# Keeping the tensor engine busy between the routing phase and the expert units while the last pair's rows are scattered

A Trainium2 kernel in raw Bass, reviewed for correctness before it was run.

## The reference

~~~python
import numpy as np
import jax
import jax.numpy as jnp
def _softmax(x, axis=-1):
    return jax.nn.softmax(x, axis=axis)
def _gelu(x):
    return jax.nn.gelu(x, approximate=True)
def _silu(x):
    return jax.nn.silu(x)
def _sigmoid(x):
    return jax.nn.sigmoid(x)
def _layernorm(x, axis=-1, eps=1e-05):
    m = jnp.mean(x, axis=axis, keepdims=True)
    v = jnp.var(x, axis=axis, keepdims=True)
    return (x - m) / jnp.sqrt(v + eps)
def _scatter_add(tgt, idx, src, axis=0):
    return tgt.at[idx].add(src)
def _segment_sum(src, seg, n):
    return jax.ops.segment_sum(src, seg, n)
kernel_name = 'mk_adj_ffn_d1_adj_r2_e8e964'
def setup_inputs(seed: int=0):
    np.random.seed(seed)
    _w = jnp.asarray
    def _rec_inputs():
        import jax
        import jax.numpy as jnp
        _gk = jax.random.key(seed)
        x = -0.0002928 + 1 * jax.random.normal(jax.random.fold_in(_gk, 1), (32, 256, 128), jnp.float32)
        _a = jax.random.bernoulli(jax.random.fold_in(_gk, 2), 0.0625, (32, 256, 256))
        _af = _a.astype(jnp.float32)
        adj = _af
        _nm = jnp.ones((32, 256), dtype=bool)
        nodemask = jnp.where(_nm, 1.0, 0.0).astype(jnp.float32)
        return (x, adj, nodemask)
    x, adj, nodemask = _rec_inputs()
    def _L0_gnn_setup():
        import jax, jax.numpy as jnp
        import numpy as np
        B, N, IN_DIM, OUT_DIM = (8, 1024, 128, 128)
        EDGE_P = 0.02
        MASK_P = 0.9
        key = jax.random.key(seed)
        ks = jax.random.split(key, 8)
        x = jax.random.normal(ks[0], (B, N, IN_DIM), dtype=jnp.float32)
        adj = (jax.random.uniform(ks[1], (B, N, N)) < EDGE_P).astype(jnp.float32)
        mask = (jax.random.uniform(ks[2], (B, N)) < MASK_P).astype(jnp.float32)
        lim1 = 1.0 / np.sqrt(IN_DIM)
        W = jax.random.uniform(ks[3], (OUT_DIM, IN_DIM), minval=-lim1, maxval=lim1, dtype=jnp.float32)
        b = jax.random.uniform(ks[4], (OUT_DIM,), minval=-lim1, maxval=lim1, dtype=jnp.float32)
        lim2 = 1.0 / np.sqrt(2 * OUT_DIM)
        a1 = jax.random.uniform(ks[5], (OUT_DIM,), minval=-lim2, maxval=lim2, dtype=jnp.float32)
        a2 = jax.random.uniform(ks[6], (OUT_DIM,), minval=-lim2, maxval=lim2, dtype=jnp.float32)
        att_b = jax.random.uniform(ks[7], (), minval=-lim2, maxval=lim2, dtype=jnp.float32)
        return {'x': x, 'adj': adj, 'mask': mask, 'W': W, 'b': b, 'a1': a1, 'a2': a2, 'att_b': att_b}
    _L0_gnn_all = _L0_gnn_setup()
    _L0_gnn_in = {k: v for k, v in _L0_gnn_all.items() if k in ('W', 'b', 'a1', 'a2', 'att_b')}
    del _L0_gnn_all
    def _L0_ffn_setup():
        import jax, jax.numpy as jnp
        import numpy as np
        B, S, H, F, E, K = (8, 2048, 128, 256, 16, 2)
        EPS = 1e-05
        key = jax.random.key(seed)
        ks = jax.random.split(key, 9)
        sc = 0.02
        return {'x': jax.random.normal(ks[0], (B, S, H), dtype=jnp.float32), 'gate_w': jax.random.normal(ks[1], (H, E), dtype=jnp.float32) * sc, 'gate_b': jnp.zeros((E,), dtype=jnp.float32), 'w1': jax.random.normal(ks[2], (E, H, F), dtype=jnp.float32) * sc, 'b1': jnp.zeros((E, F), dtype=jnp.float32), 'w2': jax.random.normal(ks[3], (E, F, H), dtype=jnp.float32) * sc, 'b2': jnp.zeros((E, H), dtype=jnp.float32), 'gamma': jnp.ones((H,), dtype=jnp.float32), 'beta': jnp.zeros((H,), dtype=jnp.float32)}
    _L0_ffn_all = _L0_ffn_setup()
    _L0_ffn_in = {k: v for k, v in _L0_ffn_all.items() if k in ('gate_w', 'gate_b', 'w1', 'b1', 'w2', 'b2', 'gamma', 'beta')}
    del _L0_ffn_all
    return {'x': x, 'adj': adj, 'nodemask': nodemask, 'L0_gnn_W': _L0_gnn_in['W'], 'L0_gnn_b': _L0_gnn_in['b'], 'L0_gnn_a1': _L0_gnn_in['a1'], 'L0_gnn_a2': _L0_gnn_in['a2'], 'L0_gnn_att_b': _L0_gnn_in['att_b'], 'L0_ffn_gate_w': _L0_ffn_in['gate_w'], 'L0_ffn_gate_b': _L0_ffn_in['gate_b'], 'L0_ffn_w1': _L0_ffn_in['w1'], 'L0_ffn_b1': _L0_ffn_in['b1'], 'L0_ffn_w2': _L0_ffn_in['w2'], 'L0_ffn_b2': _L0_ffn_in['b2'], 'L0_ffn_gamma': _L0_ffn_in['gamma'], 'L0_ffn_beta': _L0_ffn_in['beta']}
def reference(x, adj, nodemask, L0_gnn_W, L0_gnn_b, L0_gnn_a1, L0_gnn_a2, L0_gnn_att_b, L0_ffn_gate_w, L0_ffn_gate_b, L0_ffn_w1, L0_ffn_b1, L0_ffn_w2, L0_ffn_b2, L0_ffn_gamma, L0_ffn_beta):
    import jax
    import jax.numpy as jnp
    def _L0_gnn_ref(x, adj, mask, W, b, a1, a2, att_b):
        import jax, jax.numpy as jnp
        import numpy as np
        B, N, IN_DIM, OUT_DIM = (8, 1024, 128, 128)
        EDGE_P = 0.02
        MASK_P = 0.9
        h = jnp.einsum('bni,di->bnd', x, W) + b
        s1 = h @ a1
        s2 = h @ a2
        logits = s1[:, :, None] + s2[:, None, :] + att_b
        att = jax.nn.sigmoid(logits) * adj
        att = att * mask[:, :, None] * mask[:, None, :]
        att = att / (jnp.sum(att, axis=-1, keepdims=True) + 1e-08)
        h_new = jnp.einsum('bij,bjd->bid', att, h)
        return h_new * mask[:, :, None]
    def _L0_ffn_ref(x, gate_w, gate_b, w1, b1, w2, b2, gamma, beta):
        import jax, jax.numpy as jnp
        import numpy as np
        B, S, H, F, E, K = (8, 2048, 128, 256, 16, 2)
        EPS = 1e-05
        gate_logits = x @ gate_w + gate_b
        topk_vals, topk_idx = jax.lax.top_k(gate_logits, K)
        topk_w = jax.nn.softmax(topk_vals, axis=-1)
        h = jax.nn.relu(jnp.einsum('bsh,ehf->bsef', x, w1) + b1)
        expert_out = jnp.einsum('bsef,efh->bseh', h, w2) + b2
        sel = jnp.take_along_axis(expert_out, topk_idx[:, :, :, None], axis=2)
        moe = jnp.sum(topk_w[..., None] * sel, axis=2)
        y = x + moe
        mu = jnp.mean(y, axis=-1, keepdims=True)
        var = jnp.var(y, axis=-1, keepdims=True)
        return (y - mu) / jnp.sqrt(var + EPS) * gamma + beta
    x = x + _L0_gnn_ref(_layernorm(x, axis=-1), adj, nodemask, L0_gnn_W, L0_gnn_b, L0_gnn_a1, L0_gnn_a2, L0_gnn_att_b)
    x = x + _L0_ffn_ref(_layernorm(x, axis=-1), L0_ffn_gate_w, L0_ffn_gate_b, L0_ffn_w1, L0_ffn_b1, L0_ffn_w2, L0_ffn_b2, L0_ffn_gamma, L0_ffn_beta)
    return x
_drawn_inputs = setup_inputs
def setup_inputs(seed=0):
    import zlib
    import numpy as np
    out = dict(_drawn_inputs(seed))
    spreads = {'L0_ffn_gate_b': (0.0, 0.1),
     'L0_ffn_b1': (0.0, 0.8),
     'L0_ffn_b2': (0.0, 0.1),
     'L0_ffn_gamma': (1.0, 0.2),
     'L0_ffn_beta': (0.0, 0.1)}
    factors = {'L0_gnn_a1': 8.0, 'L0_ffn_w1': 3.647, 'L0_ffn_w2': 2.863}
    for name, (base, spread) in spreads.items():
        noise = np.random.default_rng([zlib.crc32(name.encode()), seed]).standard_normal(out[name].shape)
        drawn = base * np.exp(spread * noise) if base else spread * noise
        out[name] = jnp.asarray(drawn.astype(out[name].dtype))
    for name, factor in factors.items():
        out[name] = (out[name] * factor).astype(out[name].dtype)
    return out
~~~

## The kernel before

This version passed the check below.

Parts that the change does not touch are left out, as marked.

~~~python
from contextlib import ExitStack
import concourse.bass as bass
from concourse import mybir
F32 = mybir.dt.float32
BF16 = mybir.dt.bfloat16
I32 = mybir.dt.int32
U32 = mybir.dt.uint32
ALU = mybir.AluOpType
ACT = mybir.ActivationFunctionType
AX = mybir.AxisListType.X
P = 128
D = 128
GRAPHS, NODES = 32, 256
TPG = NODES // P
PAIRS = GRAPHS // 2
RSQRT_BITS = 0x5F3759DF
GUESS_BITS = RSQRT_BITS - (1 << 30) - (1 << 22)
TPP = 2 * TPG
TILES = GRAPHS * TPG
TOKENS = GRAPHS * NODES
XCHUNKS = ((0, 4), (4, 8)) + tuple((lo, lo + 8) for lo in range(8, TILES, 8))
EARLY_X = 3
TPX = max(hi - lo for lo, hi in XCHUNKS)
EXPERTS, HID, TOPK = 16, 256, 2
assert EXPERTS == PAIRS
FC = HID // P
BT = 256
TPB = BT // P
ITEMS = TOKENS * TOPK
FULL = (ITEMS - EXPERTS * (BT - 1)) // BT + 1
TAILS = (ITEMS - FULL * BT) // P + EXPERTS - 1
UNITS = FULL + TAILS
AHEAD = FULL - TAILS
LEAD = 2
ORDER = (tuple(FULL + i for i in range(LEAD)) + tuple(range(AHEAD + LEAD))
         + tuple(b for i in range(LEAD, TAILS) for b in (AHEAD + i, FULL + i)))
assert sorted(ORDER) == list(range(UNITS))
IN_RING = 11
RING = 4
OUT_RING = 8
CAP = TOKENS + P
PAD_ROW = EXPERTS * CAP
RES, TO, WEIGHT = D, 2 * D, 2 * D + 1
RW = 2 * D + 2
HA = D + 2
W2_AT = TPG * HA
GT = 4
GROUPS = TILES // GT
CRING = 4
GOT_RING = 6
STORE_LAG = 3
CBANKS = 4
POOL_X = 5
XROWS = 3
SCATTERS = TPP * TOPK
EPS = 1e-5
# ... lines 57 to 62 left out
def valid(pair):
    return not isinstance(pair, int) or 0 <= pair < PAIRS
def build(nc, x, adj, nodemask, gnn_w, gnn_cols, gnn_row, gate_w, gate_b, w1, w2, b1, b2, gamma, beta, out):
    ctx = ExitStack()
    with ctx:
        def sb(name, shape, dt=F32):
            return ctx.enter_context(nc.sbuf_tensor(name, shape, dt))
        def sem(name):
            return ctx.enter_context(nc.semaphore(name))
        sorted_x = nc.dram_tensor("sorted_x", (PAD_ROW + P, RW), F32, kind="Internal").ap()
        b2_even = nc.dram_tensor("b2_even", (EXPERTS, D), F32, kind="Internal").ap()
        token_y = nc.dram_tensor("token_y", (TOKENS * TOPK, D), F32, kind="Internal").ap()
        ident_aug = sb("ident_aug", [P, HA])
        ident = ident_aug[:, 0:P]
        before = sb("before", [P, P], BF16)
        ones = sb("ones", [P, P], BF16)
# ... lines 79 to 127 left out
        lead = sb("lead", [P, TPP])
        xrow = sb("xrow", [P, XROWS, TOPK, TPP, RW])
        xn2 = sb("xn2", [P, TPP, D])
        xn2T = sb("xn2T", [P, TPP * P])
# ... lines 132 to 137 left out
        picked = sb("picked", [P, TPP, TOPK, EXPERTS])
        rows = sb("rows", [P, XROWS, TPP, TOPK], I32)
        cnt_i = sb("cnt_i", [P, 2, EXPERTS], I32)
        held = sb("held", [P, EXPERTS])
# ... lines 142 to 151 left out
        xb = sb("xb", [P, IN_RING, TPB, RW])
        w2_sb = sb("w2_sb", [P, EXPERTS, FC * D])
        w1_sb = sb("w1_sb", [P, IN_RING, HID])
        b1_sb = sb("b1_sb", [P, FC, EXPERTS])
# ... lines 156 to 168 left out
        psum = ctx.enter_context(nc.psum_tensor("psum", [P, 8, 512], F32))
# ... lines 170 to 176 left out
        sums_v = psum[:, CBANKS + 2, 0:CRING * GT].rearrange("p (q t) -> p q t", t=GT)
        hold_ps = psum[:, CBANKS + 3, :]
        weights_in, consts_in, late_in = sem("weights_in"), sem("consts_in"), sem("late_in")
        w2_in = [sem(f"w2_in{p}") for p in range(2)]
# ... lines 181 to 187 left out
        xT_done, xT_copied = sem("xT_done"), sem("xT_copied")
        adjT_g, h_g, s1_done, h_sb_g, sig_g, att_g = (
            sem("adjT_g"), sem("h_g"), sem("s1_done"), sem("h_sb_g"), sem("sig_g"), sem("att_g"))
        agg_g, xmid_done = sem("agg_g"), sem("xmid_done")
        rstd2_done, xn2_done, xrow_done = sem("rstd2_done"), sem("xn2_done"), sem("xrow_done")
        x_kept = sem("x_kept")
        x2T_done, x2T_copied, gate_done = sem("x2T_done"), sem("x2T_copied"), sem("gate_done")
        chosen_done, rank_done, ranks_used, rows_done = (
            sem("chosen_done"), sem("rank_done"), sem("ranks_used"), sem("rows_done"))
        scattered = [sem(f"scattered{p}") for p in range(XROWS)]
        fill_done, table_cols, table_ps, table_done, filled = (
            sem("fill_done"), sem("table_cols"), sem("table_ps"), sem("table_done"), sem("filled"))
# ... lines 200 to 209 left out
        pool_passed, dve_passed, sp_passed = sem("pool_passed"), sem("dve_passed"), sem("sp_passed")
        def free_after(i):
            return 16 * SCATTERS * (i // XROWS)
        x_v = x.rearrange("g (p t) c -> p g (t c)", t=TPG)
        out_v = out.rearrange("g (p t) c -> p g (t c)", t=TPG)
# ... lines 215 to 226 left out
        def _(sp):
# ... lines 228 to 254 left out
            sp.dma_start(b2_even, b2_less).then_inc(b2_kept, 16)
            with sp.Fori(1, PAIRS // 2) as j:
                for s in range(2):
                    load_w2(2 * j + s, s)
                    load_adj(2 * j + s - 1)
            load_adj(PAIRS - 1)
            sp.dma_start(b1_sb[:, :, :], b1).then_inc(b1_in, 16)
            sp.wait_ge(b2_kept, 16)
# ... lines 263 to 278 left out
            sp.wait_ge(filled, 16 * (EXPERTS + 1))
            for slot in range(XROWS):
                sp.wait_ge(scattered[slot], 16 * SCATTERS * len(range(slot, PAIRS, XROWS)))
            sp.sem_inc(sp_passed, 1)
            for u in range(UNITS):
# ... lines 284 to 298 left out
        def _(pool):
# ... lines 300 to 309 left out
            pool.wait_ge(pool_step, 3)
            g.affine_select(out=ident[:, :], in_=ident[:, :], compare_op=ALU.not_equal, fill=1.0, base=0,
                            pattern=[[-1, P]], channel_multiplier=1).then_inc(const_done, 1)
            g.affine_select(out=before[:, :], in_=before[:, :], compare_op=ALU.is_gt, fill=0.0, base=0,
                            pattern=[[1, P]], channel_multiplier=-1).then_inc(const_done, 1)
            for dst, pattern, base, by_partition in (
# ... lines 316 to 319 left out
                g.iota(dst, pattern=pattern, base=base, channel_multiplier=by_partition,
                       allow_small_or_imprecise_dtypes=True).then_inc(const_done, 1)
            def clear_residuals(slot):
                g.memset(xrow[:, slot, 1, :, RES:RES + D], 0.0).then_inc(res_clear, 1)
# ... lines 324 to 333 left out
            def scatter(slot):
                for t in range(TPP):
                    for k in range(TOPK):
                        pool.indirect_dma_start(
                            sorted_x, bass.IndirectOffsetOnAxis(ap=rows[:, slot, t, k:k + 1], axis=0),
                            xrow[:, slot, k, t, :], None).then_inc(scattered[slot], 16)
            def turn(i, slot):
                pool.wait_ge(xrow_done, i + 1)
# ... lines 342 to 344 left out
            for c in range(POOL_X):
                rstd1_of(c)
                if c < XROWS:
                    clear_residuals(c)
            for i in range(PAIRS):
                turn(i, i % XROWS)
            def send(u):
                q, h = u % IN_RING, u % OUT_RING
# ... lines 353 to 367 left out
        def _(act):
# ... lines 369 to 387 left out
            def keep(i):
                slot = i % XROWS
                act.wait_ge(res_clear, min(i + 1, XROWS))
                if i >= XROWS:
                    act.wait_ge(scattered[slot], free_after(i))
                act.copy(xrow[:, slot, :, :, TO].bitcast(I32), result_row[:, :, bass.ds(i * TPP, TPP)])
                act.copy(xrow[:, slot, 1, :, 0:D], xn2[:, :, :])
                act.copy(xrow[:, slot, 0, :, 0:2 * D].rearrange("p t (a c) -> p t a c", c=D),
                         xn2[:, :, None, :].broadcast_to([P, TPP, 2, D])).then_inc(x_kept, 1)
            def weigh(i):
                slot = i % XROWS
                act.wait_ge(chosen_done, i + 1)
                for k in range(TOPK):
# ... lines 401 to 407 left out
            def keep_h(i, p, slot):
# ... lines 409 to 411 left out
                act.copy(h_sb[:, slot, p, :, :], h_v)
                act.copy(w2_sb[:, bass.ds(i, 1), p * D:(p + 1) * D].rearrange("p a c -> p (a c)"), h_ps[:, W2_AT:W2_AT + D]
                         ).then_inc(h_sb_g, 1)
            def sigmoids(i, p, slot):
                if p == 0:
                    act.wait_ge(s1_done, i + 1)
                act.wait_ge(h_sb_g, 2 * i + p + 1)
                if begun(i):
                    act.wait_ge(att_g, 2 * i + p - 1)
# ... lines 421 to 481 left out
            norm2(1)
            for m in range(3, PAIRS + 2):
                turn(m)
            act.wait_ge(fill_done, 1)
# ... lines 486 to 536 left out
        def _(dve):
# ... lines 538 to 543 left out
            def setup_weights():
# ... lines 545 to 552 left out
                v.tensor_copy(ident_aug[:, D + 1:D + 2], vec[:, 1:2]).then_inc(setup_dve, 1)
                v.tensor_scalar(centre, ident[:, :], -1.0 / D, None, ALU.add).then_inc(setup_dve, 1)
                step(v.tensor_copy(count[:, :], first_row[:, :]))
            def setup_projection():
# ... lines 557 to 570 left out
            def setup_gate():
                dve.wait_ge(late_in, 16 * 5)
                n = step(v.tensor_tensor(gate_aug[:, 0, :], gate_w_sb[:, :], gate_last[:, :], ALU.subtract))
                dve.wait_ge(dve_step, n)
                v.scalar_tensor_tensor(out=gate_aug[:, 1, :], in0=gate_b_bc[:, :], scalar=ident[:, D - 1:D],
                                       in1=gate_aug[:, 0, :], op0=ALU.mult, op1=ALU.add).then_inc(gate_ready, 1)
            def stats_of(c):
# ... lines 578 to 607 left out
            def place(i, n):
                slot = i % XROWS
                if i >= XROWS:
                    dve.wait_ge(scattered[slot], free_after(i))
                dve.wait_ge(dve_step, n)
                with nc.allow_low_precision(reason="whole numbers below 2**24 are summed in float32, then stored as int32"):
# ... lines 614 to 766 left out
            rstd1_of(5)
            for m in range(4, PAIRS + 1):
                turn(m)
                if m in (6, 7):
                    stats_of(m + 1)
                if m == 8:
                    rstd1_of(7)
            route_and_place(PAIRS - 1)
            dve.wait_ge(dve_step, steps[0])
            v.tensor_copy(fill_row[:, :], count[:, :]).then_inc(fill_done, 1)
# ... lines 777 to 829 left out
            dve.wait_ge(dve_step, n)
            n = step(v.tensor_scalar(blk[:, :, 1], blk[:, :, 4], -float(PAD_ROW), float(PAD_ROW), ALU.mult, ALU.add))
            dve.wait_ge(dve_step, n)
            step(v.tensor_tensor(entry[:, :, 0], blk[:, :, 3], blk[:, :, 1], ALU.add))
            n = step(v.tensor_scalar(blk[:, 0, 0:1], iota_p[:, :], float(FULL), None, ALU.is_ge))
            dve.wait_ge(dve_step, n)
            n = step(v.tensor_tensor(blk[:, 0, 1:3], entry[:, 1, :], entry[:, 0, :], ALU.subtract))
            dve.wait_ge(dve_step, n)
            v.scalar_tensor_tensor(out=blk[:, 1, 0:2], in0=blk[:, 0, 1:3], scalar=blk[:, 0, 0:1], in1=entry[:, 0, :],
                                   op0=ALU.mult, op1=ALU.add).then_inc(table_cols, 1)
            dve.wait_ge(table_ps, 1)
            v.tensor_copy(tab[:, :], psum[0:1, 0, 0:2 * P]).then_inc(table_done, 1)
            def unit_x(u):
                n = tiles_of(u) * P
                dve.wait_ge(xbT_ps_done, u + 1)
                if u >= RING:
                    dve.wait_ge(l1_done, u - RING + 1)
                v.tensor_copy(xbT[:, u % RING, 0:n], psum[:, u % 2, 0:n]).then_inc(xbT_done, 1)
            def unit_y(u):
                q, h, n = u % IN_RING, u % OUT_RING, tiles_of(u)
                e = bass.ds(dve.value_load(tab[0:1, P + ORDER[u]:P + ORDER[u] + 1], min_val=0, max_val=EXPERTS - 1), 1)
                if u >= OUT_RING:
                    dve.wait_ge(yb_out[h], 16 * sent(u - OUT_RING, OUT_RING))
                dve.wait_ge(l2_done, u + 1)
                s = step(v.tensor_tensor(
                    yb[:, h, 0:n, :], psum[:, 4 + u % 2, 0:n * D].rearrange("p (t c) -> p t c", c=D),
                    b2_bc[:, e, :].broadcast_to([P, n, D]), ALU.add))
                dve.wait_ge(dve_step, s)
                for t in range(n):
                    last = v.scalar_tensor_tensor(out=yb[:, h, t, :], in0=yb[:, h, t, :],
                                                  scalar=xb[:, q, t, WEIGHT:WEIGHT + 1],
                                                  in1=xb[:, q, t, RES:RES + D], op0=ALU.mult, op1=ALU.add)
                last.then_inc(yb_done, 1)
            def add_beta(k):
                tiles = xmid[:, bass.ds(k * GT, GT), :]
                v.tensor_tensor(tiles, tiles, beta_bc[:, None, :].broadcast_to([P, GT, D]), ALU.add)
            dve.wait_ge(table_done, 1)
            dve.wait_ge(b2_in, 16)
            for u in range(UNITS + 2):
                if u == 2:
                    unit_y(0)
                if u < UNITS:
                    unit_x(u)
                if u >= 3:
                    unit_y(u - 2)
                if u % 3 == 2 and u // 3 < GROUPS:
                    add_beta(u // 3)
            def scale(g):
                q = g % CRING
                dve.wait_ge(std_done, g + 1)
                n = step(v.reciprocal(rs3[:, q, 1, :], rs3[:, q, 0, :]))
                dve.wait_ge(dve_step, n)
                if g >= CRING:
                    dve.wait_ge(res_out[q], 16 * (g // CRING))
                for t in range(GT):
                    last = v.scalar_tensor_tensor(out=z[:, q, t, :], in0=psum[:, g % CBANKS, t * D:(t + 1) * D],
                                                  scalar=rs3[:, q, 1, t:t + 1], in1=gamma_bc[:, :], op0=ALU.mult, op1=ALU.mult)
                last.then_inc(z_done, 1)
            for g in range(GROUPS):
                scale(g)
        @block.tensor
        def _(pe):
            mm, tr = nc.tensor.matmul, nc.tensor.transpose
            pe.wait_ge(const_done, 14)
            pe.wait_ge(setup_dve, 8)
            mm(psum[0:1, 3, 0:1], vec[:, 2:3], vec[:, 3:4], start=True, stop=True).then_inc(setup_pe, 1)
            mm(psum[:, 2, 0:P], w_less[:, :], a1_bc[:, :], start=True, stop=True)
            pe.wait_ge(consts_in, 16)
            for t in range(TPG):
                last = tr(psum[:, 1, t * GRAPHS:(t + 1) * GRAPHS], mask_rows[:, :].rearrange("g (p t) -> g p t", t=TPG)[:, :, t],
                          ident[0:GRAPHS, 0:GRAPHS])
            last.then_inc(setup_pe, 1)
            mm(psum[:, 0, 0:HA], w_less[:, :], ident_aug[:, :], start=True, stop=False)
            pe.wait_ge(setup_dve, 9)
            mm(psum[:, 0, 0:HA], e_last[:, :], h_bias[:, :], start=False, stop=True).then_inc(setup_pe, 1)
            pe.wait_ge(setup_dve, 11)
            def centre_b2():
                pe.wait_ge(b2_raw_in, 16)
                mm(psum[0:EXPERTS, 7, 0:D], b2_raw, centre, start=True, stop=True).then_inc(setup_pe, 1)
            def transpose_x(i):
                pe.wait_ge(xn_done, i + 1)
                if i:
                    pe.wait_ge(xT_copied, i)
                if begun(i, 4):
                    pe.wait_ge(x2T_copied, i - 3)
                for t in range(TPP):
                    last = tr(xT_ps[:, t * P:(t + 1) * P], xn[:, t, :], ident[:, :])
                last.then_inc(xT_done, 1)
            def transpose_adj(i):
                for p in range(2):
                    pe.wait_ge(adj_in_s[p], 16 * (i + 1))
                    if begun(i):
                        pe.wait_ge(att_g, 2 * i + p - 1)
                    for jt in range(TPG):
                        for it in range(TPG):
                            last = tr(adjT_ps[:, p, jt * NODES + it * P:jt * NODES + (it + 1) * P],
                                      adj_in[:, p, it, :].rearrange("p (j u) -> p j u", u=TPG)[:, :, jt], ident[:, :])
                    last.then_inc(adjT_g, 1)
            def project(i, p, slot):
                if p == 0:
                    pe.wait_ge(xT_copied, i + 1)
                if begun(i) or p:
                    pe.wait_ge(h_sb_g, 2 * i + p)
                for t in range(TPG):
                    c = (p * TPG + t) * P
                    mm(h_v[:, t, :], xnT[:, c:c + P], w_aug[:, :], start=True, stop=True)
                if p == 0:
                    pe.wait_ge(w2_in[slot], 16 * ((i - slot) // 2 + 1))
                mm(h_ps[:, W2_AT:W2_AT + D], w2_raw[:, slot, p * P:(p + 1) * P], centre, start=True, stop=True).then_inc(h_g, 1)
            def project_s1(i):
                if begun(i):
                    pe.wait_ge(sig_g, 2 * i)
                mm(s1_ps, u1_bc[:, :], xnT[:, :], start=True, stop=True).then_inc(s1_done, 1)
            def aggregate(i, slot):
                if begun(i):
                    pe.wait_ge(xmid_done, i)
                for p in range(2):
                    pe.wait_ge(h_sb_g, 2 * i + p + 1)
                    pe.wait_ge(att_g, 2 * i + p + 1)
                    for it in range(TPG):
                        for jt in range(TPG):
                            last = mm(agg_v[:, p, it, :], att[:, p, jt, it * P:(it + 1) * P], h_sb[:, slot, p, jt, 0:D + 1],
                                      start=(jt == 0), stop=(jt == TPG - 1))
                    last.then_inc(agg_g, 1)
            def transpose_x2(i, fronts):
                pe.wait_ge(xn2_done, i + 1)
                pe.wait_ge(xT_copied, fronts)
                for t in range(TPP):
                    last = tr(xT_ps[:, t * P:(t + 1) * P], xn2[:, t, :], ident[:, :])
                last.then_inc(x2T_done, 1)
            def gate(i):
                if not begun(i):
                    pe.wait_ge(gate_ready, 1)
                pe.wait_ge(x2T_copied, i + 1)
                if begun(i):
                    pe.wait_ge(ranks_used, i)
                for t in range(TPP):
                    last = mm(gate_v[:, t, :], xn2T[:, t * P:(t + 1) * P], gate_aug[:, 1, :], start=True, stop=True)
                last.then_inc(gate_done, 1)
            def rank(i):
                pe.wait_ge(chosen_done, i + 1)
                for t in range(TPP):
                    for s in range(t):
                        mm(rank_v[:, t, :], ones[:, :], chosen[:, s, :], start=(s == 0), stop=False)
                    mm(rank_v[:, t, :], before[:, :], chosen[:, t, :], start=(t == 0), stop=True)
                for t in range(TPP):
                    last = mm(total_v, ones[:, :], chosen[:, t, :], start=(t == 0), stop=(t == TPP - 1))
                last.then_inc(rank_done, 1)
            def turn(m):
                slot = m % 2
                if valid(m + 1):
                    project(m + 1, 0, 1 - slot)
                if valid(m):
                    transpose_adj(m)
                if valid(m - 2):
                    transpose_x2(m - 2, min(m + 2, PAIRS))
                if valid(m + 1):
                    project_s1(m + 1)
                    project(m + 1, 1, 1 - slot)
                if valid(m - 2):
                    gate(m - 2)
                if valid(m + 2):
                    transpose_x(m + 2)
                if valid(m):
                    aggregate(m, slot)
                if valid(m - 2):
                    rank(m - 2)
            transpose_x(0)
            transpose_adj(0)
            project(0, 0, 0)
            project_s1(0)
            project(0, 1, 0)
            transpose_x(1)
            centre_b2()
            aggregate(0, 0)
            project(1, 0, 1)
            project_s1(1)
            project(1, 1, 1)
            transpose_adj(1)
            transpose_x(2)
            project(2, 0, 0)
            project_s1(2)
            aggregate(1, 1)
            transpose_x2(0, 3)
            project(2, 1, 0)
            transpose_adj(2)
            gate(0)
            transpose_x(3)
            project(3, 0, 1)
            project_s1(3)
            project(3, 1, 1)
            aggregate(2, 0)
            rank(0)
            transpose_x(4)
            for m in range(3, PAIRS + 2):
                turn(m)
            pe.wait_ge(table_cols, 1)
            mm(psum[0:1, 0, 0:P], blk[:, 1, 0:1], ident[:, :], start=True, stop=True)
            mm(psum[0:1, 0, P:2 * P], blk[:, 1, 1:2], ident[:, :], start=True, stop=True).then_inc(table_ps, 1)
            pe.wait_ge(table_done, 1)
            def turn_x(u):
                q = u % IN_RING
                pe.wait_ge(unit_in[q], 16 * (u // IN_RING + 1))
                if u >= 2:
                    pe.wait_ge(xbT_done, u - 1)
                for t in range(tiles_of(u)):
                    last = tr(psum[:, u % 2, t * P:(t + 1) * P], xb[:, q, t, 0:D], ident[:, :])
                last.then_inc(xbT_ps_done, 1)
            def layer1(u):
                n = tiles_of(u) * P
                pe.wait_ge(xbT_done, u + 1)
                pe.wait_ge(w1_in[u % IN_RING], 16 * (u // IN_RING + 1))
                if u >= 2:
                    pe.wait_ge(hid_done, u - 1)
                for c in range(FC):
                    last = mm(psum[:, 2 + u % 2, c * BT:c * BT + n],
                              w1_sb[:, u % IN_RING, c * P:(c + 1) * P], xbT[:, u % RING, 0:n],
                              start=True, stop=True)
                last.then_inc(l1_done, 1)
            def layer2(u, e):
                pe.wait_ge(hid_done, u + 1)
                if u >= 2:
                    pe.wait_ge(yb_done, u - 1)
                for t in range(tiles_of(u)):
                    for c in range(FC):
                        last = mm(psum[:, 4 + u % 2, t * D:(t + 1) * D], hid[:, u % RING, c, t * P:(t + 1) * P],
                                  w2_sb[:, e, c * D:(c + 1) * D].rearrange("p a c -> p (a c)"),
                                  start=(c == 0), stop=(c == FC - 1))
                last.then_inc(l2_done, 1)
            def expert_of(u):
                return bass.ds(pe.value_load(tab[0:1, P + ORDER[u]:P + ORDER[u] + 1], min_val=0, max_val=EXPERTS - 1), 1)
            pe.wait_ge(h_sb_g, 2 * PAIRS)
            e2, e1 = expert_of(0), expert_of(1)
            turn_x(0)
            layer1(0)
            turn_x(1)
            layer1(1)
            layer2(0, e2)
            for u in range(2, UNITS + 2):
                e0 = expert_of(u) if u < UNITS else None
                if u < UNITS:
                    turn_x(u)
                if 3 <= u <= UNITS:
                    layer1(u - 1)
                if u >= 3:
                    layer2(u - 2, e2)
                e1, e2 = e0, e1
            def add_pair(g):
                q, bank = g % GOT_RING, g % CBANKS
                pe.wait_ge(got_in[q], 16 * (g // GOT_RING + 1))
                if g >= CBANKS:
                    pe.wait_ge(z_done, g - CBANKS + 1)
                y_v = psum[:, bank, :].rearrange("p (t c) -> p t c", c=D)
                mm(y_v, ident[:, :], got[:, q, :, 0, :], start=True, stop=False)
                mm(y_v, ident[:, :], got[:, q, :, 1, :], start=False, stop=True).then_inc(summed, 1)
            def hold_clock(n):
                for _ in range(n):
                    mm(hold_ps, ident[:, :], w2_sb[:, 0:2, :].rearrange("p e c -> p (e c)"), start=True, stop=True)
            for u in range(UNITS - OUT_RING, UNITS):
                pe.wait_ge(yb_out[u % OUT_RING], 16 * sent(u, OUT_RING))
                hold_clock(tiles_of(u))
            hold_clock(2)
            for g in range(GROUPS):
                add_pair(g)
def kernel(x, adj, nodemask, L0_gnn_W, L0_gnn_b, L0_gnn_a1, L0_gnn_a2, L0_gnn_att_b, L0_ffn_gate_w, L0_ffn_gate_b,
           L0_ffn_w1, L0_ffn_b1, L0_ffn_w2, L0_ffn_b2, L0_ffn_gamma, L0_ffn_beta):
    import numpy as np
    import concourse.bacc as bacc
    from concourse.bass_utils import run_bass_kernel_spmd
    w1, w2 = np.asarray(L0_ffn_w1), np.asarray(L0_ffn_w2)
    w2 = w2.transpose(0, 2, 1)
    b1 = np.asarray(L0_ffn_b1).reshape(EXPERTS, FC, P).transpose(2, 1, 0)
    a1, a2, b = np.asarray(L0_gnn_a1), np.asarray(L0_gnn_a2), np.asarray(L0_gnn_b)
    att_b = np.asarray(L0_gnn_att_b).reshape(1)
    arrays = dict(
        x=x, adj=adj, nodemask=nodemask, gnn_w=L0_gnn_W, gnn_cols=np.stack([a1, a2, b], axis=1),
        gnn_row=np.concatenate([b, att_b, att_b]), gate_w=L0_ffn_gate_w, gate_b=L0_ffn_gate_b, w1=w1, w2=w2,
        b1=b1, b2=np.asarray(L0_ffn_b2).T,
        gamma=L0_ffn_gamma, beta=L0_ffn_beta)
    arrays = {f"{name}_dram": np.ascontiguousarray(a) for name, a in arrays.items()}
    nc = bacc.Bacc("TRN2", target_bir_lowering=False, num_devices=1)
    args = [nc.dram_tensor(name, a.shape, F32, kind="ExternalInput").ap() for name, a in arrays.items()]
    out = nc.dram_tensor("out_dram", (GRAPHS, NODES, D), F32, kind="ExternalOutput").ap()
    build(nc, *args, out)
    return run_bass_kernel_spmd(nc, [arrays], core_ids=[0]).results[0]["out_dram"]
~~~

## The change

Once the unit table is built, the tensor engine has nothing to do until the last sorted rows reach DRAM and the first units are loaded, so its clock can drop before the expert matmuls begin. The change moves `hold_clock` ahead of the unit phase and issues one dummy 512-column matmul as each of the last pair's eight scatters lands, then three more. The dummy products go to the spare bank `hold_ps` and are never read. The same helper still serves the wait before the final combine.

~~~diff
--- before.py
+++ after.py
@@ -1026,8 +1026,16 @@
             pe.wait_ge(table_cols, 1)
             mm(psum[0:1, 0, 0:P], blk[:, 1, 0:1], ident[:, :], start=True, stop=True)
             mm(psum[0:1, 0, P:2 * P], blk[:, 1, 1:2], ident[:, :], start=True, stop=True).then_inc(table_ps, 1)
             pe.wait_ge(table_done, 1)
+            def hold_clock(n):
+                for _ in range(n):
+                    mm(hold_ps, ident[:, :], w2_sb[:, 0:2, :].rearrange("p e c -> p (e c)"), start=True, stop=True)
+            pe.wait_ge(h_sb_g, 2 * PAIRS)
+            for k in range(1, SCATTERS + 1):
+                pe.wait_ge(scattered[(PAIRS - 1) % XROWS], free_after(PAIRS - 1) + 16 * k)
+                hold_clock(1)
+            hold_clock(3)
             def turn_x(u):
                 q = u % IN_RING
                 pe.wait_ge(unit_in[q], 16 * (u // IN_RING + 1))
                 if u >= 2:
@@ -1081,11 +1089,8 @@
                     pe.wait_ge(z_done, g - CBANKS + 1)
                 y_v = psum[:, bank, :].rearrange("p (t c) -> p t c", c=D)
                 mm(y_v, ident[:, :], got[:, q, :, 0, :], start=True, stop=False)
                 mm(y_v, ident[:, :], got[:, q, :, 1, :], start=False, stop=True).then_inc(summed, 1)
-            def hold_clock(n):
-                for _ in range(n):
-                    mm(hold_ps, ident[:, :], w2_sb[:, 0:2, :].rearrange("p e c -> p (e c)"), start=True, stop=True)
             for u in range(UNITS - OUT_RING, UNITS):
                 pe.wait_ge(yb_out[u % OUT_RING], 16 * sent(u, OUT_RING))
                 hold_clock(tiles_of(u))
             hold_clock(2)
~~~

## The check

The check is the build for the chip, then a run in the instruction-level simulator with its race detector on. The run must end, and the outputs must be finite and agree with the reference within bounds. The ways it can end:

A. it passes
B. a data race: two accesses to the same memory (SBUF, PSUM or DRAM) that nothing orders, a PSUM bank conflict among them
C. a semaphore race: a wait that different increments can meet, or an increment or clear that is not ordered with a wait and can change what the wait sees
D. deadlock or hang: instructions wait on each other for ever, whether the build finds the cycle, the simulator stops, or the run times out
E. NaN or inf turns up in an output or on the way
F. wrong values: finite, but they differ from the reference by more than the check allows
G. a read of memory that was never written or still holds another tile's data, or an access out of bounds
H. the build refuses the kernel: no space, an operand or instruction that the hardware rules do not allow, or a check of the builder such as low-precision accumulation
I. the chip stops the program with an error

## The review, before the run

**Values waited for.** `SCATTERS = TPP * TOPK` is 4 * 2 = 8. `(PAIRS - 1) % XROWS` is 15 % 3 = 0, and `free_after(15)` is 16 * 8 * 5 = 640. Slot 0 serves pairs 0, 3, 6, 9, 12 and 15, which gives 48 scatters and a final count of 768. The new loop waits for 656, 672, ..., 768. The last value equals SP's own wait, `16 * SCATTERS * len(range(slot, PAIRS, XROWS))`, so every value is reached.

**Who increments.** `scatter(slot)` issues eight `indirect_dma_start` calls back to back, each ending in `.then_inc(scattered[slot], 16)`. No wait separates them, so all eight can be in flight on one semaphore.

The start value 640 is fixed. ACT's `keep` and DVE's `place` both wait for `free_after(i)` before pair 15's rows are made, and `turn` waits for `xrow_done`. From 640 upward nothing orders the eight completions.

**Least trusted place.** This is `pe.wait_ge(scattered[(PAIRS - 1) % XROWS], free_after(PAIRS - 1) + 16 * k)` for k = 1 to 7. The wait for 656 can be met by any one of eight DMAs. It can also be met by sixteen single increments from several of them, because each DMA engine posts its own +1. The Trainium skill's page "DMA: Bandwidth & Descriptors" warns of exactly this with two DMAs in flight on one semaphore. It says issue from the same queue does not order completion.

Only k = 8 has a single meaning, since every increment is then in. The visible older waits on this semaphore are all whole batches: `free_after(i)` in `keep` and `place`, and SP's total. `filled` is likewise waited for at `16 * (EXPERTS + 1)`, and loads in flight have a semaphore per ring slot (`unit_in[q]`, `yb_out[h]`, `adj_in_s[p]`).

The dummy matmuls do not use the scattered rows, so values would survive. A race detector that checks semaphore waits need not see data use to object, however. Partial waits such as `setup_dve` 8 and 9 are a different case, because one engine increments in program order.

**PSUM bank 7.** `hold_ps` is `psum[:, CBANKS + 3, :]`, one full bank of 512 fp32. `centre_b2` uses it during setup, and the routing phase may use it through views not shown. DVE's routing reads precede `table_done`, which PE waits for. ACT's work is covered by `h_sb_g`, `att_g` and `x2T_copied`, which PE has waited for up to pair 15. The unit phase uses banks 0–5 and the sums use bank 6. The later `hold_clock` calls are on the same engine. Safe as far as shown.

**Operands.** `w2_sb[:, 0:2, :]` is written by ACT in `keep_h`. The added `pe.wait_ge(h_sb_g, 2 * PAIRS)` precedes the first dummy matmul, so both halves of experts 0 and 1 are written. `ident` is long finished. The shape is 128 x 128 against 128 x 512 fp32, with `start=True, stop=True`. The later use passed with the same helper.

**Deadlock.** Pair 15's scatters need `rank(15)` and DVE and ACT work, all of which PE feeds before this point. DVE needs `table_ps`, issued before the new waits. SP's loads follow its own scatter waits and do not need PE here. No cycle is visible.

**Definition order.** `hold_clock` is defined earlier in the same function and stays visible at its later calls. `hold_ps`, `scattered` and `free_after` are in the enclosing scope.

**Numerics.** Nothing reads `hold_ps`, and results cannot change unless ordering changes. PE only starts later.

The one open suspicion is the set of intermediate counts. It would be harmless only if the checker treats completions of one software queue as ordered.

A 18%, B 4%, C 73%, D 2%, E 0%, F 1%, G 1%, H 1%, I 0%.

Forecast: C.

## The result

The version failed with a semaphore race.

~~~text
SemaphoreRace: PE (I-12575) waits for semaphore $151 scattered0 >= 656, which can be met by Pool (I-2259) (incremented it to 656) and also by Pool (I-2280) (incremented it to 768): on hardware the wait may pass after either.
~~~

## The repair

A later version passed the same check. Against the failing version:

~~~diff
--- before.py
+++ after.py
@@ -1025,22 +1025,21 @@
                 turn(m)
             pe.wait_ge(table_cols, 1)
             mm(psum[0:1, 0, 0:P], blk[:, 1, 0:1], ident[:, :], start=True, stop=True)
             mm(psum[0:1, 0, P:2 * P], blk[:, 1, 1:2], ident[:, :], start=True, stop=True).then_inc(table_ps, 1)
             pe.wait_ge(table_done, 1)
             def hold_clock(n):
                 for _ in range(n):
                     mm(hold_ps, ident[:, :], w2_sb[:, 0:2, :].rearrange("p e c -> p (e c)"), start=True, stop=True)
             pe.wait_ge(h_sb_g, 2 * PAIRS)
-            for k in range(1, SCATTERS + 1):
-                pe.wait_ge(scattered[(PAIRS - 1) % XROWS], free_after(PAIRS - 1) + 16 * k)
-                hold_clock(1)
-            hold_clock(3)
+            for i, n in ((PAIRS - 2, 20), (PAIRS - 1, 4)):
+                pe.wait_ge(scattered[i % XROWS], free_after(i) + 16 * SCATTERS)
+                hold_clock(n)
             def turn_x(u):
                 q = u % IN_RING
                 pe.wait_ge(unit_in[q], 16 * (u // IN_RING + 1))
                 if u >= 2:
                     pe.wait_ge(xbT_done, u - 1)
                 for t in range(tiles_of(u)):
                     last = tr(psum[:, u % 2, t * P:(t + 1) * P], xb[:, q, t, 0:D], ident[:, :])
                 last.then_inc(xbT_ps_done, 1)
             def layer1(u):
~~~

## Why

**The fault.** The added loop puts PE on a semaphore that several unordered DMAs raise together:

`pe.wait_ge(scattered[(PAIRS - 1) % XROWS], free_after(PAIRS - 1) + 16 * k)`

`(PAIRS - 1) % XROWS` is 15 % 3 = 0, so the semaphore is `scattered[0]`, which the tool prints as `scattered0`. `free_after(15)` is 16 * 8 * (15 // 3) = 640. For k = 1 the wait is for 656, and for k = 8 it is for 768. These are the two values in the message.

On the raising side, `scatter(slot)` runs `for t in range(TPP)` and `for k in range(TOPK)`. That issues 4 * 2 = 8 `pool.indirect_dma_start` calls, each ending in `.then_inc(scattered[slot], 16)`. Nothing stands between them, so all eight can be in flight at once.

The value before them is settled at 640. For pair 15 both `keep` and `place` wait for `free_after(i)`, and Pool's `turn` waits for `xrow_done`. Above 640 the order of completion is open.

In the simulated run one Pool DMA took the count to 656 and another took it to 768. The tool names these two as increments that can each meet the wait. A wait for 656 asks only that sixteen counts have come, and any of the eight can supply them. The author's "as each scatter lands" therefore has no fixed meaning for k = 1. The argument is the same for k = 2 to 7. Only k = 8 requires every increment.

**The repair.** The loop over k is replaced by two waits, each for a whole batch:

`pe.wait_ge(scattered[i % XROWS], free_after(i) + 16 * SCATTERS)`

For i = 14 the slot is 2 and the value is 16 * 8 * 4 + 128 = 640. Slot 2 serves pairs 2, 5, 8, 11 and 14, so 640 is its final count. For i = 15 the slot is 0 and the value is 640 + 128 = 768, again the final count. Neither wait can pass while any of its batch is outstanding, so the order inside the batch no longer matters. This cures the ambiguity; it does not hide it. SP already waits for these same totals in `16 * SCATTERS * len(range(slot, PAIRS, XROWS))`.

The counts 20 and 4, in place of eight single matmuls and three more, have nothing to do with the race. They restore the aim of the change. With no partial progress to wait on, PE starts a longer run of dummy matmuls after pair 14's batch and a shorter one after pair 15's. The early definition of `hold_clock`, the wait on `h_sb_g`, the operands and the bank `hold_ps` stay as they were. The later version passed with them.

**Not settled.** The tool reported only the wait for 656. That the waits up to 752 would also be refused follows from the same code but was not shown. Keeping only the k = 8 wait with some dummy matmuls after it should pass too (not run). No timing is shown, so how well either version holds the clock is unknown.

## On a chip

No harm to the results is visible in the code. The gated matmuls read only `ident` and `w2_sb` and write `hold_ps`, which nothing shown reads, while the loads of scattered rows depend on SP's own full-count waits. The ambiguity itself is real on a chip: the Trainium skill's page "DMA: Bandwidth & Descriptors" says that increments of DMAs sharing a semaphore mix, so the dummy matmuls could start at other moments than intended, and a consumer of one scatter's data behind such a wait could read stale bytes.

## The review in hindsight

The review chose the right letter, and its "Least trusted place" is the line the tool refused. The deciding step was to look at the increments as well as the final total. It noted that "No wait separates them, so all eight can be in flight on one semaphore", then saw that the visible older waits on `scattered` were all for whole batches. The arithmetic starts from 640 and gives 656 for k = 1 and 768 for k = 8, the two values in the message.

It also separated two questions that are easy to merge: whether the dummy matmuls use the scattered data, and whether the wait has one meaning. It saw that the first answer is no and did not take that as a pass. The remaining doubt, whether completions on one software queue count as ordered, is answered by the run: they do not. One slip does not touch the argument: the review lists `yb_out[h]` among the loads, though `unit_y` waits for it before it writes `yb` again, so it belongs to transfers out of `yb`.

## What to carry to other kernels

When a wait is added on a DMA semaphore, list every DMA that can be in flight on it at that moment. If there is more than one and nothing orders them, then of the values above the count already fenced, only one that needs all of their increments has a single meaning; a value part way through the batch can be met by any of them, even when one queue issues them all. The checker refused such a wait here although the instructions behind it do not touch the transferred data. To follow progress in steps, wait on whole batches whose starting counts are already fenced and check that no later transfer on the same semaphore can be issued before the batch has landed, or give each in-flight transfer its own semaphore.
